# PSUM bank reallocation: one attention-output accumulator bank instead of two, a fourth auxiliary bank, and a rescheduled Z split

A Trainium2 kernel in raw Bass, reviewed for correctness before it was run.

## The reference

~~~python
import numpy as np
import jax
import jax.numpy as jnp
def _softmax(x, axis=-1):
    return jax.nn.softmax(x, axis=axis)
def _gelu(x):
    return jax.nn.gelu(x, approximate=True)
def _silu(x):
    return jax.nn.silu(x)
def _sigmoid(x):
    return jax.nn.sigmoid(x)
def _layernorm(x, axis=-1, eps=1e-05):
    m = jnp.mean(x, axis=axis, keepdims=True)
    v = jnp.var(x, axis=axis, keepdims=True)
    return (x - m) / jnp.sqrt(v + eps)
def _scatter_add(tgt, idx, src, axis=0):
    return tgt.at[idx].add(src)
def _segment_sum(src, seg, n):
    return jax.ops.segment_sum(src, seg, n)
kernel_name = 'mk_recurrent_d1_jaxref_r8_f07194'
def setup_inputs(seed: int=0):
    np.random.seed(seed)
    _w = jnp.asarray
    def _L0_attn_setup():
        import jax, jax.numpy as jnp
        import numpy as np
        key = jax.random.key(seed)
        ks = jax.random.split(key, 5)
        B, S, D = (1, 512, 256)
        H, Dh = (16, 128)
        scale = 1.0 / np.sqrt(D).astype(np.float32)
        return {'x': jax.random.normal(ks[0], (B, S, D), dtype=jnp.float32), 'W_K': jax.random.normal(ks[1], (H, Dh, D), dtype=jnp.float32) * scale, 'W_Q': jax.random.normal(ks[2], (H, Dh, D), dtype=jnp.float32) * scale, 'W_V': jax.random.normal(ks[3], (H, Dh, D), dtype=jnp.float32) * scale, 'W_O': jax.random.normal(ks[4], (D, H * Dh), dtype=jnp.float32) * scale}
    _L0_attn_in = _L0_attn_setup()
    def _L0_ffn_setup():
        import jax, jax.numpy as jnp
        import numpy as np
        B_, S, D = (4, 512, 256)
        OUT = 256
        E, R = (8, 16)
        ALPHA = 32.0
        SCALING = ALPHA / R
        key = jax.random.key(seed)
        ks = jax.random.split(key, 6)
        x = jax.random.normal(ks[0], (B_, S, D), dtype=jnp.float32)
        W_base = jax.random.normal(ks[1], (OUT, D), dtype=jnp.float32) * D ** (-0.5)
        b_base = jax.random.normal(ks[2], (OUT,), dtype=jnp.float32) * 0.01
        router_W = jax.random.normal(ks[3], (E, D), dtype=jnp.float32) * D ** (-0.5)
        A = jax.random.normal(ks[4], (E, R, D), dtype=jnp.float32) * D ** (-0.5)
        Bw = jax.random.normal(ks[5], (E, OUT, R), dtype=jnp.float32) * 0.02
        return {'x': x, 'W_base': W_base, 'b_base': b_base, 'router_W': router_W, 'A': A, 'Bw': Bw}
    _L0_ffn_in = _L0_ffn_setup()
    _d = {'L0_attn_x': _L0_attn_in['x'], 'L0_attn_W_K': _L0_attn_in['W_K'], 'L0_attn_W_Q': _L0_attn_in['W_Q'], 'L0_attn_W_V': _L0_attn_in['W_V'], 'L0_attn_W_O': _L0_attn_in['W_O'], 'L0_ffn_W_base': _L0_ffn_in['W_base'], 'L0_ffn_b_base': _L0_ffn_in['b_base'], 'L0_ffn_router_W': _L0_ffn_in['router_W'], 'L0_ffn_A': _L0_ffn_in['A'], 'L0_ffn_Bw': _L0_ffn_in['Bw']}
    _x0 = _d['L0_attn_x']
    _d['L0_attn_x'] = jax.random.normal(jax.random.fold_in(jax.random.key(seed), 1), (1, 2048, 256), dtype=_x0.dtype)
    del _x0
    return _d
def reference(L0_attn_x, L0_attn_W_K, L0_attn_W_Q, L0_attn_W_V, L0_attn_W_O, L0_ffn_W_base, L0_ffn_b_base, L0_ffn_router_W, L0_ffn_A, L0_ffn_Bw):
    def _L0_attn_ref(x, W_K, W_Q, W_V, W_O):
        import jax, jax.numpy as jnp
        import numpy as np
        b, pos, d_model = x.shape
        d_head = W_K.shape[1]
        k = jnp.einsum('ihd,bpd->biph', W_K, x)
        q = jnp.einsum('ihd,bpd->biph', W_Q, x)
        v = jnp.einsum('ihd,bpd->biph', W_V, x)
        scores = jnp.einsum('biph,biqh->biqp', k, q)
        mask = jnp.tril(jnp.ones((pos, pos), dtype=x.dtype))
        masked = scores * mask - jnp.float32(10000000000.0) * (1.0 - mask)
        attn = jax.nn.softmax(masked / jnp.sqrt(jnp.float32(d_head)), axis=-1)
        z = jnp.einsum('biqp,biph->biqh', attn, v)
        z_flat = jnp.transpose(z, (0, 2, 1, 3)).reshape(b, pos, -1)
        out = jnp.einsum('df,bqf->bqd', W_O, z_flat)
        return out
    def _L0_ffn_ref(x, W_base, b_base, router_W, A, Bw):
        import jax, jax.numpy as jnp
        import numpy as np
        B_, S, D = (4, 512, 256)
        OUT = 256
        E, R = (8, 16)
        ALPHA = 32.0
        SCALING = ALPHA / R
        base_out = jnp.einsum('bsd,od->bso', x, W_base) + b_base
        logits = jnp.einsum('bsd,ed->bse', jax.lax.stop_gradient(x), router_W)
        routing_probs = jax.nn.softmax(logits, axis=-1)
        expert_idx = jnp.argmax(routing_probs, axis=-1)
        onehot = jax.nn.one_hot(expert_idx, E, dtype=x.dtype)
        h = jnp.einsum('bsd,erd->bser', x, A)
        h = h * onehot[..., None]
        delta = jnp.einsum('bser,eor->bso', h, Bw)
        return base_out + delta * SCALING
    x = L0_attn_x
    xn = _layernorm(x, axis=-1)
    s = _L0_attn_ref(xn, L0_attn_W_K, L0_attn_W_Q, L0_attn_W_V, L0_attn_W_O)
    g = _silu(_L0_ffn_ref(xn, L0_ffn_W_base, L0_ffn_b_base, L0_ffn_router_W, L0_ffn_A, L0_ffn_Bw))
    x = x + s * g
    return x
_drawn_inputs = setup_inputs
def setup_inputs(seed=0):
    import zlib
    import numpy as np
    out = dict(_drawn_inputs(seed))
    spreads = {}
    factors = {'L0_ffn_b_base': 25.325}
    for name, (base, spread) in spreads.items():
        noise = np.random.default_rng([zlib.crc32(name.encode()), seed]).standard_normal(out[name].shape)
        drawn = base * np.exp(spread * noise) if base else spread * noise
        out[name] = jnp.asarray(drawn.astype(out[name].dtype))
    for name, factor in factors.items():
        out[name] = (out[name] * factor).astype(out[name].dtype)
    return out
~~~

## The kernel before

This version passed the check below.

~~~python
from collections import namedtuple
from contextlib import ExitStack
import concourse.bass as bass
from concourse import mybir
ALU = mybir.AluOpType
ACT = mybir.ActivationFunctionType
AX = mybir.AxisListType.X
F32 = mybir.dt.float32
F32R = mybir.dt.float32r
BF16 = mybir.dt.bfloat16
P = 128
TB = 4
BW = TB * P
LAG = 3
PROBS = LAG + 1
SCORE_BANKS = 3
SEED_AHEAD = 2
ORDER_LAG = 6
AUX_BANKS = 3
MASKED = -1.0e10
SCALING = 2.0
EPS = 1e-5
Score = namedtuple("Score", "n head g kt")
Value = namedtuple("Value", "n head g kt")
RowMax = namedtuple("RowMax", "aux head g q c last")
Project = namedtuple("Project", "aux ev which head b")
ProjectV = namedtuple("ProjectV", "aux ev pair b half")
SplitZ = namedtuple("SplitZ", "gi")
Sums = namedtuple("Sums", "aux gi")
Out = namedtuple("Out", "aux gi half")
Normed = namedtuple("Normed", "aux ev c b")
Base = namedtuple("Base", "b")
def number(kinds):
    plan, aux, ev = [], 0, 0
    for kind, args in kinds:
        if kind in (Normed, Project, ProjectV):
            plan.append(kind(aux, ev, *args))
            ev += 1
        elif kind in (RowMax, Sums, Out):
            plan.append(kind(aux, *args))
        else:
            plan.append(kind(*args))
            continue
        aux += 1
    return plan, aux, ev
def row_maxes(head, g, blocks=None):
    return [(RowMax, (head, g, q, c)) for c in (range(g + 1) if blocks is None else blocks) for q in range(TB)]
def mark_last(kinds):
    left = {}
    for kind, args in kinds:
        if kind is RowMax:
            left[args[:2]] = left.get(args[:2], 0) + 1
    whole = {args[:2] for kind, args in kinds if kind is RowMax and args[3] == args[1]}
    marked = []
    for kind, args in kinds:
        if kind is RowMax:
            left[args[:2]] -= 1
            args += (left[args[:2]] == 0 and args[:2] in whole,)
        marked.append((kind, args))
    return marked
def start_jobs(NB):
    kinds = [(Normed, (c, b)) for b in range(NB) for c in range(2)]
    kinds += [(Project, (w, 0, b)) for b in range(2) for w in "kq"] + [(Project, ("q", 0, 2))]
    return kinds + row_maxes(0, 0) + row_maxes(0, 1) + row_maxes(0, 2, (0, 1))
SCHEDULE = (
    "w V10 Pk02 V00 w M0202 Pk03 V01 w z7 | s7 | Pq03 | o70 M0222 v | v o71 M0311 | v M0212 S0 | M0232 v M0313 "
    "M0321 | v V11 M0333 V21 v Z0 | M0320 v M0332 | M0330 M0301 | O00 v v M0302 M0303 | v O01 M0322 | v M0300 | "
    "M0331 v M0310 Pk10 Pq11 | | v V20 v | M0323 M1120 | v M0312 v Pk11 | | S1 v Pq10 | M1131 v | M1010 Z1 M1020 "
    "v | v v O10 | V31 v | | v M1000 O11 v | v M1110 | M1121 S2 | Z2 v | V30 M1111 v Pq12 | M1130 v M1201 | v "
    "M1100 | M1030 v | v | M1101 v M1200 | O20 Pk12 v | M1220 v M1210 | M1232 M1212 M1222 v v M1230 v | O21 | "
    "M1202 Pq13 | v M1211 v S3 | M1322 | v M1310 Z3 M1221 | v | v O30 O31 | M1231 M1312 v | M1301 S4 v Z4 M1300 | "
    "v v Pk13 | M1321 Pk21 | M1311 v | v | M1332 v O40 | v M1302 | O41 M1330 v | v M1303 M1313 | M1331 v | M1333 "
    "v M1320 v M1323 | Pq21 v | | Pk20 v | v S5 | Z5 v M2121 | v | M2101 v Pq20 v | v | M2010 O50 O51 M2000 | v "
    "Pq22 | M2030 v | v M2020 | v v M2201 Z6 | M2120 v | S6 | M2221 v M2211 | M2131 v v M2230 | M2100 v O60 M2200 "
    "| M2210 v M2220 | O61 v | M2111 | M2110 v M2130 | v M2231 "
)
AFTER_LAST = "w w w z7 s7 o70 o71"
def plan_program(PAIRS, NB):
    steps = [(h, g, kt) for h in range(2 * PAIRS) for g in range(NB) for kt in range(TB * (g + 1))]
    listed = SCHEDULE.split("|")
    tiles, groups = len(steps) // PAIRS, 2 * NB
    assert NB == 4 and len(listed) == tiles
    kinds, values = start_jobs(NB), iter(range(len(steps)))
    def follow(codes, i):
        for code in codes.split():
            what, digits = code[0], tuple(int(digit) for digit in code[1:] if digit.isdigit())
            if what in "wzso" and i == 0:
                continue
            if what in "vw":
                m = next(values)
                kinds.append((Value, (m, *steps[m])))
            elif what in "ZSOzso":
                gi = (i if what.isupper() else i - 1) * groups + digits[0]
                kinds.append(({"Z": SplitZ, "S": Sums, "O": Out}[what.upper()], (gi, *digits[1:])))
            elif what == "V":
                kinds.append((ProjectV, (i, *digits)))
            elif 2 * i + digits[0] < 2 * PAIRS:
                head = 2 * i + digits[0]
                which = (code[1], head) if what == "P" else (head,)
                kinds.append(({"P": Project, "M": RowMax}[what], (*which, *digits[1:])))
    for n, step in enumerate(steps):
        kinds.append((Score, (n, *step)))
        follow(listed[n % tiles], n // tiles)
    follow(AFTER_LAST, PAIRS)
    assert next(values, None) is None
    kinds.insert(kinds.index((Sums, (groups * PAIRS - 1,))), (Base, (0,)))
    return number(mark_last(kinds))
def attention_layer(nc, x, wqk, wv, wo, ffn_w, lora_b, bias, out):
    S, D = x.shape[1], x.shape[2]
    DC = D // P
    NT, NB = S // P, S // BW
    H = wqk.shape[1]
    PAIRS = H // 2
    E = 8
    R = lora_b.shape[0] // E
    FW = D + E + E * R
    SCALE = float(P) ** -0.5
    assert DC == 2 and NT == TB * NB and H % 2 == 0 and E * R == P
    plan, AUX_JOBS, _ = plan_program(PAIRS, NB)
    TILES = 2 * TB * NB * (NB + 1) // 2
    GROUPS = 2 * NB
    with ExitStack() as ctx:
        def sb(name, shape, dt=F32):
            return ctx.enter_context(nc.sbuf_tensor(name, shape, dt))
        def sem(name):
            return ctx.enter_context(nc.semaphore(name))
        xT_hi, xT_lo = (sb(f"xT_{s}", [P, DC, S], F32R) for s in ("hi", "lo"))
        kT_hi, kT_lo = (sb(f"kT_{s}", [P, 6, BW], F32R) for s in ("hi", "lo"))
        qT_hi, qT_lo = (sb(f"qT_{s}", [P, NB, BW], F32R) for s in ("hi", "lo"))
        v_hi, v_lo = (sb(f"v_{s}", [P, NT, 2 * P], F32R) for s in ("hi", "lo"))
        probs = sb("probs", [P, PROBS, BW])
        p_hi, p_lo = (sb(f"p_{s}", [P, PROBS, BW], F32R) for s in ("hi", "lo"))
        z_hi, z_lo = (sb(f"z_{s}", [P, BW], F32R) for s in ("hi", "lo"))
        colsum = sb("colsum", [P, 2, BW])
        partmax = sb("partmax", [P, NB, TB, NB])
        rowmax = sb("rowmax", [P, NB, TB])
        spread = sb("spread", [P, 2, BW])
        maxrow = sb("maxrow", [P, NB, BW])
        sums = sb("sums", [P, 2, TB])
        rinv = sb("rinv", [P, 2, TB])
        acc = sb("acc", [P, NT, D])
        wraw = sb("wraw", [P, 3, BW])
        wqk_hi, wqk_lo = (sb(f"wqk_{s}", [P, 2, 2, DC, P], F32R) for s in ("hi", "lo"))
        wv_hi, wv_lo = (sb(f"wv_{s}", [P, DC, 2 * P], F32R) for s in ("hi", "lo"))
        wo_hi, wo_lo = (sb(f"wo_{s}", [P, 2, D], F32R) for s in ("hi", "lo"))
        ident = sb("ident", [P, P])
        ident_bf = sb("ident_bf", [P, P], BF16)
        mask_bf = sb("mask_bf", [P, P], BF16)
        mask_rows = sb("mask_rows", [P, BW])
        zeros = sb("zeros", [P, P])
        wait_slot = sb("wait_slot", [P, AUX_BANKS])
        ones = sb("ones", [P, P])
        ones_r = sb("ones_r", [P, P], F32R)
        stats = sb("stats", [P, NT, 6])
        moments = sb("moments", [P, NT, 2])
        rstd = sb("rstd", [P, 6, NT])
        rank = sb("rank", [P, TB, E])
        route = sb("route", [P, 6, TB, E])
        routed = sb("routed", [P, TB, E * R])
        rT_hi, rT_lo = (sb(f"rT_{s}", [P, TB, P], F32R) for s in ("hi", "lo"))
        gate = sb("gate", [P, 2, TB, D])
        masked_row = gate[:, :, :, :].rearrange("p a t d -> p (a t d)")[:, 0:AUX_BANKS * BW]\
            .rearrange("p (k n) -> p k n", k=AUX_BANKS)
        ps = ctx.enter_context(nc.psum_tensor("ps", [P, 8, BW], F32))
        st = [ps[:, k, :] for k in range(SCORE_BANKS)]
        zb = [ps[:, SCORE_BANKS + k, :] for k in range(2)]
        aux = [ps[:, SCORE_BANKS + 2 + k, :] for k in range(AUX_BANKS)]
        max_dram = nc.dram_tensor("max_dram", (H * NB, BW), F32, kind="Internal").ap()
        x_in = [sem(f"x_in{b}") for b in range(NB)]
        wqk_in, wv_in, wo_in = sem("wqk_in"), sem("wv_in"), sem("wo_in")
        weight_hi = sem("weight_hi")
        wqk_ready, wv_ready, wo_ready = sem("wqk_ready"), sem("wv_ready"), sem("wo_ready")
        consts = sem("consts")
        made = sem("made")
        moments_done = sem("moments_done")
        sqrt_done = sem("sqrt_done")
        normed = sem("normed")
        acc_clear = sem("acc_clear")
        aux_full = sem("aux_full")
        aux_hi = sem("aux_hi")
        aux_free = sem("aux_free")
        max_ready = sem("max_ready")
        max_out = sem("max_out")
        max_spread = [sem(f"max_spread{k}") for k in range(2)]
        max_ordered = sem("max_ordered")
        bits_set = sem("bits_set")
        seeded = sem("seeded")
        scores_ready = sem("scores_ready")
        probs_ready = sem("probs_ready")
        hi_ready = sem("hi_ready")
        lo_ready = sem("lo_ready")
        sum_done = sem("sum_done")
        rinv_ready = sem("rinv_ready")
        z_full = sem("z_full")
        z_hi_ready, z_lo_ready = sem("z_hi_ready"), sem("z_lo_ready")
        ffn_in = sem("ffn_in")
        ffn_w_ready = sem("ffn_w_ready")
        base_full = sem("base_full")
        routing = sem("routing")
        routed_ready = sem("routed_ready")
        routedT = sem("routedT")
        routedT_hi, routedT_lo = sem("routedT_hi"), sem("routedT_lo")
        lora_done = sem("lora_done")
        gated = sem("gated")
        x_again = [sem(f"x_again{k}") for k in range(2)]
        attended = sem("attended")
        result = sem("result")
        stored = sem("stored")
        def k_slot(head, b):
            return NB + b if head % 2 and b < 2 else b
        scores = [job for job in plan if isinstance(job, Score)]
        first_tile = {job.head * NB + job.g: job.n for job in scores if job.kt == 0}
        max_blocks = [job.head * NB + job.g for job in plan if isinstance(job, RowMax) and job.last]
        order_at, tile = [], 0
        for job in plan:
            if isinstance(job, Score):
                tile = job.n + 1
            elif isinstance(job, RowMax) and job.last:
                order_at.append(tile and min(tile - 1 + ORDER_LAG, first_tile[job.head * NB + job.g] - SEED_AHEAD))
        def columns(t):
            return P * (t.kt % TB) if t.kt // TB == t.g else 0
        def tiles_until(gi):
            return gi // GROUPS * TILES + sum(TB * (k % NB + 1) for k in range(gi % GROUPS + 1))
        def mm3(dst, w_hi, w_lo, m_hi, m_lo, first=True, last=True, seed=False):
            nc.tensor.matmul(dst, w_hi, m_hi, start=first, stop=False, skip_group_check=seed)
            nc.tensor.matmul(dst, w_hi, m_lo, start=False, stop=False, skip_group_check=seed)
            return nc.tensor.matmul(dst, w_lo, m_hi, start=False, stop=last, skip_group_check=seed)
        def ffn_banks(b):
            return ps[:, TB * (b % 2):TB * (b % 2 + 1), :]
        def routed_T(b):
            return ffn_banks(b + 1)[:, TB - 1, :].rearrange("p (t n) -> p t n", t=TB)
        def f32(ap):
            return ap.bitcast(F32)
        def evacuated(job):
            src = aux[job.aux % AUX_BANKS]
            if isinstance(job, Normed):
                cols = slice(job.b * BW, (job.b + 1) * BW)
                return src, xT_hi[:, job.c, cols], xT_lo[:, job.c, cols]
            if isinstance(job, ProjectV):
                t = TB * job.b + 2 * job.half
                return (src.rearrange("p (t n) -> p t n", t=2), v_hi[:, t:t + 2, :], v_lo[:, t:t + 2, :])
            hi, lo = (qT_hi, qT_lo) if job.which == "q" else (kT_hi, kT_lo)
            slot = job.b if job.which == "q" else k_slot(job.head, job.b)
            return src, hi[:, slot, :], lo[:, slot, :]
        block = ctx.enter_context(nc.Block())
        @block.sync
        def _(sp):
            xt = x[0].rearrange("(b t p) d -> b p t d", p=P, t=TB)
            for b in range(NB):
                sp.dma_start(acc[:, TB * b:TB * (b + 1), :], xt[b]).then_inc(x_in[b], 16)
                if b == 0:
                    sp.dma_start(wraw[:, 0, :], wqk[:, 0, :]).then_inc(wqk_in, 16)
                    sp.dma_start(wraw[:, 1, :], wv[:, 0, :]).then_inc(wv_in, 16)
                    sp.dma_start(wraw[:, 2, :], wo[:, 0, :]).then_inc(wo_in, 16)
            def weights(raw, src, nth, ready, count, arrived):
                sp.wait_ge(ready, count)
                sp.dma_start(wraw[:, raw, :], src[:, nth, :]).then_inc(arrived, 16)
            def ffn_weights():
                sp.wait_ge(wqk_ready, H)
                sp.wait_ge(wv_ready, PAIRS)
                sp.wait_ge(wo_ready, PAIRS)
                for c in range(DC):
                    sp.dma_start(wraw[:, c, 0:FW], ffn_w[:, c, :]).then_inc(ffn_in, 16)
                sp.dma_start(wraw[:, 2, 0:D], lora_b).then_inc(ffn_in, 16)
                sp.dma_start(wraw[:, 2, D:2 * D], bias.partition_broadcast(P)).then_inc(ffn_in, 16)
            blocks = 0
            for job in plan:
                if isinstance(job, RowMax) and job.last:
                    blocks += 1
                    row = max_dram[job.head * NB + job.g]
                    sp.wait_ge(max_ready, blocks)
                    sp.dma_start(row.rearrange("(p t) -> p t", t=TB), rowmax[:, job.g, :]).then_inc(max_out, 16)
                    sp.wait_ge(max_out, 16 * blocks)
                    k = (blocks - 1) % 2
                    if blocks > 2:
                        sp.wait_ge(max_ordered, blocks - 2)
                    sp.dma_start(spread[:, k, :], row.partition_broadcast(P)).then_inc(max_spread[k], 16)
                if not isinstance(job, Score):
                    continue
                i, at, last = job.n // TILES, job.n % TILES, job.n // TILES == PAIRS - 1
                if at == 0:
                    weights(0, wqk, 2 * i + 1, wqk_ready, 2 * i + 1, wqk_in)
                if at == 1 and not last:
                    weights(1, wv, i + 1, wv_ready, i + 1, wv_in)
                if at == 10 and not last:
                    weights(2, wo, i + 1, wo_ready, i + 1, wo_in)
                if at == 12 and not last:
                    weights(0, wqk, 2 * i + 2, wqk_ready, 2 * i + 2, wqk_in)
                if at == 12 and last:
                    ffn_weights()
            out_t = out[0].rearrange("(b t p) d -> b p t d", p=P, t=TB)
            sp.wait_ge(lo_ready, PAIRS * TILES)
            sp.wait_ge(sum_done, PAIRS * TILES)
            for b in range(NB):
                k = b % 2
                if b >= 2:
                    sp.wait_ge(result, b - 1)
                sp.dma_start(probs[:, 2 * k:2 * k + 2, :].rearrange("p a (t d) -> p (a t) d", d=D), xt[b])\
                  .then_inc(x_again[k], 16)
                if b:
                    sp.wait_ge(result, b)
                    sp.dma_start(out_t[b - 1], acc[:, TB * (b - 1):TB * b, :]).then_inc(stored, 16)
            sp.wait_ge(result, NB)
            sp.dma_start(out_t[NB - 1], acc[:, TB * (NB - 1):, :]).then_inc(stored, 16)
            sp.wait_ge(stored, 16 * NB)
        @block.gpsimd
        def _(pool):
            def split_weights(raw, hi, lo, arrived, count, nth, ready):
                pool.wait_ge(arrived, count)
                nc.gpsimd.tensor_tensor(hi, raw, zeros[:, 0:1].broadcast_to([P, raw.shape[-1]]), ALU.add)\
                  .then_inc(weight_hi, 1)
                pool.wait_ge(weight_hi, nth)
                nc.gpsimd.tensor_tensor(lo, raw, f32(hi), ALU.subtract).then_inc(ready, 1)
            def flat(t):
                return t.rearrange("p a b -> p (a b)") if len(t.shape) == 3 else t.rearrange("p a b c -> p (a b c)")
            nc.gpsimd.memset(ident[:, :], 0.0).then_inc(made, 1)
            nc.gpsimd.memset(ident_bf[:, :], 0.0).then_inc(made, 1)
            nc.gpsimd.memset(mask_bf[:, :], 0.0).then_inc(made, 1)
            nc.gpsimd.memset(mask_rows[:, :], 0.0).then_inc(made, 1)
            nc.gpsimd.memset(zeros[:, :], 0.0)
            nc.gpsimd.memset(ones[:, :], 1.0).then_inc(made, 1)
            for e in range(E):
                nc.gpsimd.memset(rank[:, :, e:e + 1], float(E - e))
            pool.wait_ge(made, 5)
            diagonal = dict(compare_op=ALU.not_equal, base=0, pattern=[[-1, P]], channel_multiplier=1)
            nc.gpsimd.affine_select(out=ident[:, :], in_=ident[:, :], fill=1.0, **diagonal)
            nc.gpsimd.affine_select(out=ident_bf[:, :], in_=ident_bf[:, :], fill=1.0, **diagonal)
            nc.gpsimd.affine_select(out=mask_bf[:, :], in_=mask_bf[:, :], compare_op=ALU.is_ge, fill=MASKED,
                                    base=0, pattern=[[1, P]], channel_multiplier=-1)
            nc.gpsimd.affine_select(out=mask_rows[:, BW - P:], in_=mask_rows[:, BW - P:], compare_op=ALU.is_ge,
                                    fill=MASKED, base=0, pattern=[[-1, P]], channel_multiplier=1)
            nc.gpsimd.tensor_copy(ones_r[:, :], ones[:, :]).then_inc(consts, 1)
            split_weights(wraw[:, 0, :], flat(wqk_hi[:, 0]), flat(wqk_lo[:, 0]), wqk_in, 16, 1, wqk_ready)
            split_weights(wraw[:, 1, :], flat(wv_hi[:, :, :]), flat(wv_lo[:, :, :]), wv_in, 16, 2, wv_ready)
            normed_jobs = sum(isinstance(job, Normed) for job in plan)
            pool.wait_ge(aux_full, normed_jobs)
            nc.gpsimd.memset(acc[:, :, :], 0.0).then_inc(acc_clear, 1)
            his = 2
            for job in plan:
                if not isinstance(job, Score):
                    continue
                n, c0 = job.n, columns(job)
                gi = job.head * NB + job.g
                total, tile = colsum[:, gi % 2, :], probs[:, n % PROBS, :]
                pool.wait_ge(probs_ready, n + 1)
                if job.kt == 0:
                    if job.g == 0:
                        nc.gpsimd.tensor_tensor(total[:, 0:P], tile[:, 0:P], zeros[:, :], ALU.add)
                elif job.kt == 1:
                    before = probs[:, (n - 1) % PROBS, :]
                    nc.gpsimd.tensor_tensor(total[:, c0:], before[:, c0:], tile[:, c0:], ALU.add)\
                      .then_inc(sum_done, 2)
                else:
                    pool.wait_ge(sum_done, n)
                    nc.gpsimd.tensor_tensor(total[:, c0:], total[:, c0:], tile[:, c0:], ALU.add)\
                      .then_inc(sum_done, 1)
                i, at, last = n // TILES, n % TILES, n // TILES == PAIRS - 1
                if at == 6:
                    split_weights(wraw[:, 2, :], flat(wo_hi[:, :, :]), flat(wo_lo[:, :, :]),
                                  wo_in, 16 * (i + 1), his + 1, wo_ready)
                    his += 1
                if at == 8:
                    split_weights(wraw[:, 0, :], flat(wqk_hi[:, 1]), flat(wqk_lo[:, 1]),
                                  wqk_in, 16 * (2 * i + 2), his + 1, wqk_ready)
                    his += 1
                if last:
                    for k, (step, raw, w_hi, w_lo) in enumerate((
                            (6, wraw[:, 0, 0:FW], flat(wqk_hi[:, 0])[:, 0:FW], flat(wqk_lo[:, 0])[:, 0:FW]),
                            (10, wraw[:, 2, 0:D], wv_hi[:, 0, :], wv_lo[:, 0, :]),
                            (14, wraw[:, 2, D:2 * D], wv_hi[:, 1, :], wv_lo[:, 1, :]),
                            (18, wraw[:, 1, 0:FW], flat(wqk_hi[:, 1])[:, 0:FW], flat(wqk_lo[:, 1])[:, 0:FW]))):
                        if at == TILES // 2 + step:
                            split_weights(raw, w_hi, w_lo, ffn_in, 64, his + 1, ffn_w_ready)
                            his += 1
                if at == TILES // 2 + 6 and not last:
                    split_weights(wraw[:, 0, :], flat(wqk_hi[:, 0]), flat(wqk_lo[:, 0]),
                                  wqk_in, 16 * (2 * i + 3), his + 1, wqk_ready)
                    his += 1
                if at == TILES // 2 + 14 and not last:
                    split_weights(wraw[:, 1, :], flat(wv_hi[:, :, :]), flat(wv_lo[:, :, :]),
                                  wv_in, 16 * (i + 2), his + 1, wv_ready)
                    his += 1
        @block.scalar
        def _(act):
            act.wait_ge(moments_done, 1)
            nc.scalar.activation(rstd[:, 1, :], rstd[:, 0, :], ACT.Sqrt).then_inc(sqrt_done, 1)
            def order_maxima(gi):
                block = max_blocks.index(gi)
                act.wait_ge(max_spread[block % 2], 16 * (block // 2 + 1))
                if gi >= NB:
                    act.wait_ge(seeded, tiles_until(gi - NB))
                nc.scalar.activation(maxrow[:, gi % NB, :].rearrange("p (t n) -> p t n", t=TB),
                                     spread[:, block % 2, :].rearrange("p (n t) -> p t n", t=TB),
                                     ACT.Copy, scale=-1.0).then_inc(max_ordered, 1)
            def seed(job):
                if job.n >= SCORE_BANKS:
                    act.wait_ge(hi_ready, job.n - SCORE_BANKS + 1)
                if job.kt == 0:
                    act.wait_ge(max_ordered, max_blocks.index(job.head * NB + job.g) + 1)
                c0 = columns(job)
                nc.scalar.activation(st[job.n % SCORE_BANKS][:, c0:], maxrow[:, job.g, c0:], ACT.Copy)\
                  .then_inc(seeded, 1)
            ordered = 0
            for job in plan:
                if isinstance(job, (Normed, Project, ProjectV)):
                    src, hi, _ = evacuated(job)
                    act.wait_ge(aux_full, job.aux + 1)
                    nc.scalar.activation(hi, src, ACT.Copy).then_inc(aux_hi, 1)
                elif isinstance(job, Score):
                    n, c0 = job.n, columns(job)
                    k = n % PROBS
                    while ordered < len(max_blocks) and order_at[ordered] <= n:
                        order_maxima(max_blocks[ordered])
                        ordered += 1
                    if n == 0:
                        act.wait_ge(bits_set, 1)
                        for ahead in scores[:SEED_AHEAD]:
                            seed(ahead)
                    act.wait_ge(scores_ready, n + 1)
                    if n >= PROBS:
                        act.wait_ge(sum_done, n - PROBS + 1)
                    src = st[n % SCORE_BANKS][:, c0:]
                    nc.scalar.activation(probs[:, k, c0:], src, ACT.Exp, scale=SCALE).then_inc(probs_ready, 1)
                    nc.scalar.activation(p_hi[:, k, c0:], src, ACT.Exp, scale=SCALE).then_inc(hi_ready, 1)
                    if n + SEED_AHEAD < len(scores):
                        seed(scores[n + SEED_AHEAD])
                elif isinstance(job, SplitZ):
                    act.wait_ge(z_full, job.gi + 1)
                    nc.scalar.activation(z_hi[:, :], zb[job.gi % 2], ACT.Copy).then_inc(z_hi_ready, 1)
            for b in range(NB):
                act.wait_ge(routedT, b + 1)
                nc.scalar.activation(rT_hi[:, :, :], routed_T(b), ACT.Copy).then_inc(routedT_hi, 1)
                act.wait_ge(lora_done, b + 1)
                if b >= 2:
                    act.wait_ge(attended, b - 1)
                nc.scalar.activation(gate[:, b % 2, :, :], ffn_banks(b)[:, :, 0:D], ACT.Silu).then_inc(gated, 1)
        @block.vector
        def _(dve):
            for b in range(NB):
                dve.wait_ge(x_in[b], 16)
                for t in range(TB * b, TB * (b + 1)):
                    op = nc.vector.bn_stats(stats[:, t, :], acc[:, t, :])
            op.then_inc(normed, 1)
            dve.wait_ge(normed, 1)
            for t in range(NT):
                op = nc.vector.bn_aggr(moments[:, t, :], stats[:, t, :])
            op.then_inc(normed, 1)
            dve.wait_ge(normed, 2)
            nc.vector.tensor_scalar(rstd[:, 0, :], moments[:, :, 1], EPS, None, ALU.add).then_inc(moments_done, 1)
            dve.wait_ge(sqrt_done, 1)
            r, v = rstd[:, 2, :], rstd[:, 0, :]
            nc.vector.reciprocal(r, rstd[:, 1, :]).then_inc(normed, 1)
            dve.wait_ge(normed, 3)
            nc.vector.tensor_tensor(rstd[:, 3, :], r, r, ALU.mult).then_inc(normed, 1)
            dve.wait_ge(normed, 4)
            nc.vector.scalar_tensor_tensor(rstd[:, 4, :], rstd[:, 3, :], -0.5, v, ALU.mult, ALU.mult)\
              .then_inc(normed, 1)
            dve.wait_ge(normed, 5)
            nc.vector.scalar_tensor_tensor(rstd[:, 5, :], rstd[:, 4, :], 1.5, r, ALU.add, ALU.mult)\
              .then_inc(normed, 1)
            dve.wait_ge(normed, 6)
            for t in range(NT):
                nc.vector.tensor_scalar(acc[:, t, :], acc[:, t, :], moments[:, t, 0:1], rstd[:, 5, t:t + 1],
                                        ALU.subtract, ALU.mult).then_inc(normed, 1)
            dve.wait_ge(consts, 1)
            def lo_part(n, c0):
                k = n % PROBS
                dve.wait_ge(hi_ready, n + 1)
                nc.vector.tensor_tensor(p_lo[:, k, c0:], probs[:, k, c0:], f32(p_hi[:, k, c0:]), ALU.subtract)\
                  .then_inc(lo_ready, 1)
            waiting = []
            for job in plan:
                if isinstance(job, (Normed, Project, ProjectV)):
                    src, hi, lo = evacuated(job)
                    dve.wait_ge(aux_hi, job.ev + 1)
                    nc.vector.tensor_tensor(lo, src, f32(hi), ALU.subtract).then_inc(aux_free, 1)
                elif isinstance(job, RowMax):
                    src = aux[job.aux % AUX_BANKS]
                    dst = partmax[:, job.g, job.q, job.c:job.c + 1]
                    dve.wait_ge(aux_full, job.aux + 1)
                    if job.c < job.g:
                        nc.vector.reduce_max(dst, src, axis=AX).then_inc(aux_free, 1)
                    else:
                        w = P * (job.q + 1)
                        k = job.aux % AUX_BANKS
                        nc.vector.memset(wait_slot[:, k:k + 1], 0.0)
                        nc.vector.tensor_tensor_reduce(
                            out=masked_row[:, k, 0:w], in0=src[:, 0:w], in1=mask_rows[:, BW - w:], scale=1.0,
                            scalar=-3.0e38, op0=ALU.add, op1=ALU.max, accum_out=dst).then_inc(aux_free, 1)
                    if job.last:
                        dve.wait_ge(aux_free, job.aux + 1)
                        nc.vector.reduce_max(rowmax[:, job.g, :], partmax[:, job.g, :, 0:job.g + 1],
                                             axis=AX).then_inc(max_ready, 1)
                elif isinstance(job, Score):
                    if waiting:
                        lo_part(*waiting.pop(0))
                    waiting.append((job.n, columns(job)))
                elif isinstance(job, Value):
                    while waiting and waiting[0][0] <= job.n:
                        lo_part(*waiting.pop(0))
                elif isinstance(job, SplitZ):
                    dve.wait_ge(z_hi_ready, job.gi + 1)
                    nc.vector.tensor_tensor(z_lo[:, :], zb[job.gi % 2], f32(z_hi[:, :]), ALU.subtract)\
                      .then_inc(z_lo_ready, 1)
                elif isinstance(job, Sums):
                    dve.wait_ge(aux_full, job.aux + 1)
                    nc.vector.reduce_sum(sums[:, job.gi % 2, :],
                                         aux[job.aux % AUX_BANKS].rearrange("p (t n) -> p t n", t=TB), axis=AX)\
                      .then_inc(aux_free, 1)
                    dve.wait_ge(aux_free, job.aux + 1)
                    nc.vector.reciprocal(rinv[:, job.gi % 2, :], sums[:, job.gi % 2, :]).then_inc(rinv_ready, 1)
                elif isinstance(job, Out):
                    dve.wait_ge(aux_full, job.aux + 1)
                    if job.half == 0:
                        dve.wait_ge(rinv_ready, job.gi + 1)
                    if job.gi == 0:
                        dve.wait_ge(acc_clear, 1)
                    for k in range(2):
                        q = 2 * job.half + k
                        dst = acc[:, TB * (job.gi % NB) + q, :]
                        op = nc.vector.scalar_tensor_tensor(
                            dst, aux[job.aux % AUX_BANKS][:, k * D:(k + 1) * D],
                            rinv[:, job.gi % 2, q:q + 1], dst, ALU.mult, ALU.add)
                    op.then_inc(aux_free, 1)
            def bcast(ap, k):
                return ap[:, :, None].broadcast_to([P, TB, k])
            def route_block(b):
                dve.wait_ge(base_full, b + 1)
                banks, step = ffn_banks(b), 5 * b
                logits = banks[:, :, D:D + E]
                def chain(op):
                    nonlocal step
                    step += 1
                    op.then_inc(routing, 1)
                    dve.wait_ge(routing, step)
                chain(nc.vector.reduce_max(route[:, 0, :, 0], logits, axis=AX))
                chain(nc.vector.tensor_tensor(route[:, 1], logits, bcast(route[:, 0, :, 0], E), ALU.is_equal))
                chain(nc.vector.tensor_tensor(route[:, 2], route[:, 1], rank[:, :, :], ALU.mult))
                chain(nc.vector.reduce_max(route[:, 3, :, 0], route[:, 2], axis=AX))
                chain(nc.vector.tensor_tensor(route[:, 4], route[:, 2], bcast(route[:, 3, :, 0], E), ALU.is_equal))
                for t in range(TB):
                    op = nc.vector.scalar_tensor_tensor(
                        routed[:, t, :].rearrange("p (e r) -> p e r", e=E),
                        banks[:, t, D + E:FW].rearrange("p (e r) -> p e r", e=E), SCALING,
                        route[:, 4, t, :][:, :, None].broadcast_to([P, E, R]), ALU.mult, ALU.mult)
                op.then_inc(routed_ready, 1)
            route_block(0)
            for b in range(NB):
                dve.wait_ge(routedT_hi, b + 1)
                nc.vector.tensor_tensor(rT_lo[:, :, :], routed_T(b), f32(rT_hi[:, :, :]), ALU.subtract)\
                  .then_inc(routedT_lo, 1)
                if b + 1 < NB:
                    route_block(b + 1)
                dve.wait_ge(gated, b + 1)
                k, a = b % 2, acc[:, TB * b:TB * (b + 1), :]
                dve.wait_ge(aux_free, AUX_JOBS)
                nc.vector.tensor_tensor(a, a, gate[:, k, :, :], ALU.mult).then_inc(attended, 1)
                dve.wait_ge(attended, b + 1)
                dve.wait_ge(x_again[k], 16 * (b // 2 + 1))
                nc.vector.tensor_tensor(a, a, probs[:, 2 * k:2 * k + 2, :].rearrange("p a (t d) -> p (a t) d", d=D),
                                        ALU.add).then_inc(result, 1)
        @block.tensor
        def _(pe):
            pe.wait_ge(consts, 1)
            for bank in st:
                for q in range(TB):
                    op = nc.tensor.matmul(bank[:, q * P:(q + 1) * P], ones_r[:, :], ones_r[:, :], start=q == 0,
                                          stop=True, skip_group_check=True)
            op.then_inc(bits_set, 1)
            def base(b, tiles):
                for t in tiles:
                    tok = TB * b + t
                    tile = slice(tok * P, (tok + 1) * P)
                    for c in range(DC):
                        w_hi, w_lo = (w[:, c].rearrange("p a b c -> p (a b c)")[:, 0:FW] for w in (wqk_hi, wqk_lo))
                        op = mm3(ffn_banks(b)[:, t, 0:FW], xT_hi[:, c, tile], xT_lo[:, c, tile], w_hi, w_lo,
                                 c == 0, c == DC - 1)
                    for w in (wv_hi, wv_lo):
                        op = nc.tensor.matmul(ffn_banks(b)[:, t, 0:D], ones_r[0:1, :], w[0:1, 1, :],
                                              start=False, stop=True, skip_group_check=True)
                if t == TB - 1:
                    op.then_inc(base_full, 1)
            made = {}
            for job in plan:
                if hasattr(job, "aux"):
                    dst = aux[job.aux % AUX_BANKS]
                    if job.aux >= AUX_BANKS:
                        pe.wait_ge(aux_free, job.aux - AUX_BANKS + 1)
                if isinstance(job, Normed):
                    for t in range(TB):
                        tok = TB * job.b + t
                        pe.wait_ge(normed, 6 + tok + 1)
                        op = nc.tensor.transpose(dst[:, t * P:(t + 1) * P],
                                                 acc[:, tok, job.c * P:(job.c + 1) * P], ident[:, :])
                    op.then_inc(aux_full, 1)
                    made["x", job.b] = job.aux
                elif isinstance(job, Project):
                    pe.wait_ge(wqk_ready, job.head + 1)
                    if job.head == 0:
                        pe.wait_ge(aux_free, made["x", job.b] + 1)
                    w, par = "qk".index(job.which), job.head % 2
                    cols = slice(job.b * BW, (job.b + 1) * BW)
                    for c in range(DC):
                        op = mm3(dst, wqk_hi[:, par, w, c, :], wqk_lo[:, par, w, c, :],
                                 xT_hi[:, c, cols], xT_lo[:, c, cols], c == 0, c == DC - 1)
                    op.then_inc(aux_full, 1)
                    made[job.which, job.head, job.b] = job.aux
                elif isinstance(job, ProjectV):
                    pe.wait_ge(wv_ready, job.pair + 1)
                    for t in range(2):
                        tok = TB * job.b + 2 * job.half + t
                        tile = slice(tok * P, (tok + 1) * P)
                        for c in range(DC):
                            op = mm3(dst[:, t * 2 * P:(t + 1) * 2 * P], xT_hi[:, c, tile], xT_lo[:, c, tile],
                                     wv_hi[:, c, :], wv_lo[:, c, :], c == 0, c == DC - 1)
                    op.then_inc(aux_full, 1)
                    made["v", job.pair, job.b] = job.aux
                elif isinstance(job, RowMax):
                    if (job.head, job.g, job.c) not in made:
                        made[job.head, job.g, job.c] = job.aux
                        pe.wait_ge(aux_free, max(made["q", job.head, job.g], made["k", job.head, job.c]) + 1)
                    w = P * (job.q + 1) if job.c == job.g else BW
                    nc.tensor.matmul(dst[:, 0:w], qT_hi[:, job.g, job.q * P:(job.q + 1) * P],
                                     kT_hi[:, k_slot(job.head, job.c), 0:w], start=True, stop=True)\
                      .then_inc(aux_full, 1)
                elif isinstance(job, Score):
                    n, c0 = job.n, columns(job)
                    pe.wait_ge(seeded, n + 1)
                    dst = st[n % SCORE_BANKS][:, c0:]
                    slot, tile = k_slot(job.head, job.kt // TB), slice(P * (job.kt % TB), P * (job.kt % TB + 1))
                    op = mm3(dst, kT_hi[:, slot, tile], kT_lo[:, slot, tile], qT_hi[:, job.g, c0:],
                             qT_lo[:, job.g, c0:], False, True, seed=True)
                    if job.kt // TB == job.g:
                        op = nc.tensor.matmul(dst[:, 0:P], ident_bf[:, :], mask_bf[:, :], start=False, stop=True,
                                              skip_group_check=True)
                    op.then_inc(scores_ready, 1)
                elif isinstance(job, Value):
                    n, c0 = job.n, columns(job)
                    gi, k = job.head * NB + job.g, n % PROBS
                    if job.head % 2 == 0 and job.kt == TB * job.g:
                        pe.wait_ge(aux_free, made["v", job.head // 2, job.kt // TB] + 1)
                    pe.wait_ge(lo_ready, n + 1)
                    dst = zb[gi % 2][:, c0:]
                    cols = slice(P * (job.head % 2), P * (job.head % 2 + 1))
                    op = mm3(dst, v_hi[:, job.kt, cols], v_lo[:, job.kt, cols], p_hi[:, k, c0:],
                             p_lo[:, k, c0:], job.kt == 0, job.kt == TB * (job.g + 1) - 1)
                    if job.kt == TB * (job.g + 1) - 1:
                        op.then_inc(z_full, 1)
                elif isinstance(job, Base):
                    pe.wait_ge(ffn_w_ready, DC + 2)
                    pe.wait_ge(hi_ready, PAIRS * TILES)
                    base(job.b, range(TB))
                elif isinstance(job, Sums):
                    pe.wait_ge(sum_done, tiles_until(job.gi))
                    for q in range(TB):
                        op = nc.tensor.transpose(dst[:, q * P:(q + 1) * P], colsum[:, job.gi % 2, q * P:(q + 1) * P],
                                                 ident[:, :])
                    op.then_inc(aux_full, 1)
                elif isinstance(job, Out):
                    pe.wait_ge(wo_ready, job.gi // GROUPS + 1)
                    pe.wait_ge(z_lo_ready, job.gi + 1)
                    for k in range(2):
                        tile = slice((2 * job.half + k) * P, (2 * job.half + k + 1) * P)
                        op = mm3(dst[:, k * D:(k + 1) * D], z_hi[:, tile], z_lo[:, tile],
                                 wo_hi[:, job.gi % GROUPS // NB, :], wo_lo[:, job.gi % GROUPS // NB, :])
                    op.then_inc(aux_full, 1)
            pe.wait_ge(aux_free, AUX_JOBS)
            for b in range(NB):
                if b:
                    pe.wait_ge(gated, b)
                if b + 1 < NB:
                    base(b + 1, (0, 1))
                pe.wait_ge(routed_ready, b + 1)
                for t in range(TB):
                    op = nc.tensor.transpose(routed_T(b)[:, t, :], routed[:, t, :], ident[:, :])
                op.then_inc(routedT, 1)
                if b + 1 < NB:
                    base(b + 1, (2,))
                pe.wait_ge(routedT_lo, b + 1)
                for t in range(TB):
                    dst = ffn_banks(b)[:, t, 0:D]
                    for k, (a, w) in enumerate(((rT_hi, wv_hi), (rT_hi, wv_lo), (rT_lo, wv_hi))):
                        op = nc.tensor.matmul(dst, a[:, t, :], w[:, 0, :], start=False, stop=k == 2,
                                              skip_group_check=True)
                op.then_inc(lora_done, 1)
                if b + 1 < NB:
                    base(b + 1, (3,))
def kernel(L0_attn_x, L0_attn_W_K, L0_attn_W_Q, L0_attn_W_V, L0_attn_W_O, L0_ffn_W_base, L0_ffn_b_base,
           L0_ffn_router_W, L0_ffn_A, L0_ffn_Bw):
    import numpy as np
    import concourse.bacc as bacc
    from concourse.bass_utils import run_bass_kernel_spmd
    f = np.ascontiguousarray
    x = f(np.asarray(L0_attn_x))
    H, Dh, D = L0_attn_W_Q.shape
    DC = D // 128
    def chunked(w):
        w = np.asarray(w)
        w = w.reshape(w.shape[:-1] + (DC, 128))
        return np.moveaxis(w, (-1, -2), (0, -2))
    wqk = f(np.stack([chunked(L0_attn_W_Q), chunked(L0_attn_W_K)], axis=2)).reshape(128, H, 2 * DC * Dh)
    wv = chunked(np.asarray(L0_attn_W_V).reshape(H // 2, 2 * Dh, D))
    wv = f(wv).reshape(128, H // 2, DC * 2 * Dh)
    wo = f(np.asarray(L0_attn_W_O).reshape(D, H, Dh).transpose(2, 1, 0)).reshape(Dh, H // 2, 2 * D)
    E, R, _ = L0_ffn_A.shape
    ffn_w = np.concatenate([np.asarray(L0_ffn_W_base), np.asarray(L0_ffn_router_W),
                            np.asarray(L0_ffn_A).reshape(E * R, D)], axis=0)
    ffn_w = f(chunked(ffn_w))
    lora_b = f(np.asarray(L0_ffn_Bw).transpose(0, 2, 1)).reshape(E * R, D)
    arrays = {"x": x, "wqk": wqk, "wv": wv, "wo": wo, "ffn_w": ffn_w, "lora_b": lora_b,
              "bias": f(np.asarray(L0_ffn_b_base))}
    nc = bacc.Bacc("TRN2", target_bir_lowering=False, num_devices=1)
    args = [nc.dram_tensor(f"{n}_dram", a.shape, mybir.dt.from_np(a.dtype), kind="ExternalInput").ap()
            for n, a in arrays.items()]
    out = nc.dram_tensor("out_dram", x.shape, mybir.dt.from_np(x.dtype), kind="ExternalOutput").ap()
    attention_layer(nc, *args, out)
    r = run_bass_kernel_spmd(nc, [{f"{n}_dram": a for n, a in arrays.items()}], core_ids=[0])
    return r.results[0]["out_dram"]
~~~

## The change

The kernel gives the auxiliary jobs (projections, row maxima, sums, output projections) a fourth PSUM bank, so that the tensor engine can run one job further ahead of evacuation. The bank comes from the attention-value accumulator, which drops from two alternating banks to one. Each `SplitZ` now stands directly after the last value tile of its group in the schedule. The tensor engine waits on `z_lo_ready` before a group's first value matmul, so the single bank is drained before it is restarted.

~~~diff
--- before.py
+++ after.py
@@ -15,9 +15,9 @@
 PROBS = LAG + 1
 SCORE_BANKS = 3
 SEED_AHEAD = 2
 ORDER_LAG = 6
-AUX_BANKS = 3
+AUX_BANKS = 4
 MASKED = -1.0e10
 SCALING = 2.0
 EPS = 1e-5
 Score = namedtuple("Score", "n head g kt")
@@ -62,18 +62,18 @@
     kinds = [(Normed, (c, b)) for b in range(NB) for c in range(2)]
     kinds += [(Project, (w, 0, b)) for b in range(2) for w in "kq"] + [(Project, ("q", 0, 2))]
     return kinds + row_maxes(0, 0) + row_maxes(0, 1) + row_maxes(0, 2, (0, 1))
 SCHEDULE = (
-    "w V10 Pk02 V00 w M0202 Pk03 V01 w z7 | s7 | Pq03 | o70 M0222 v | v o71 M0311 | v M0212 S0 | M0232 v M0313 "
-    "M0321 | v V11 M0333 V21 v Z0 | M0320 v M0332 | M0330 M0301 | O00 v v M0302 M0303 | v O01 M0322 | v M0300 | "
-    "M0331 v M0310 Pk10 Pq11 | | v V20 v | M0323 M1120 | v M0312 v Pk11 | | S1 v Pq10 | M1131 v | M1010 Z1 M1020 "
-    "v | v v O10 | V31 v | | v M1000 O11 v | v M1110 | M1121 S2 | Z2 v | V30 M1111 v Pq12 | M1130 v M1201 | v "
+    "w V10 Pk02 V00 w M0202 Pk03 V01 w z7 | s7 | Pq03 | o70 M0222 v | v o71 M0311 | v M0212 S0 | M0232 v Z0 M0313 "
+    "M0321 | v V11 M0333 V21 v | M0320 v M0332 | M0330 M0301 | O00 v v M0302 M0303 | v O01 M0322 | v M0300 | "
+    "M0331 v Z1 M0310 Pk10 Pq11 | | v V20 v | M0323 M1120 | v M0312 v Pk11 | | S1 v Pq10 | M1131 v | M1010 M1020 "
+    "v | v v O10 | V31 v | | v M1000 O11 v Z2 | v M1110 | M1121 S2 | v | V30 M1111 v Pq12 | M1130 v M1201 | v "
     "M1100 | M1030 v | v | M1101 v M1200 | O20 Pk12 v | M1220 v M1210 | M1232 M1212 M1222 v v M1230 v | O21 | "
-    "M1202 Pq13 | v M1211 v S3 | M1322 | v M1310 Z3 M1221 | v | v O30 O31 | M1231 M1312 v | M1301 S4 v Z4 M1300 | "
-    "v v Pk13 | M1321 Pk21 | M1311 v | v | M1332 v O40 | v M1302 | O41 M1330 v | v M1303 M1313 | M1331 v | M1333 "
-    "v M1320 v M1323 | Pq21 v | | Pk20 v | v S5 | Z5 v M2121 | v | M2101 v Pq20 v | v | M2010 O50 O51 M2000 | v "
-    "Pq22 | M2030 v | v M2020 | v v M2201 Z6 | M2120 v | S6 | M2221 v M2211 | M2131 v v M2230 | M2100 v O60 M2200 "
-    "| M2210 v M2220 | O61 v | M2111 | M2110 v M2130 | v M2231 "
+    "M1202 Pq13 | v M1211 v S3 | M1322 | v Z3 M1310 M1221 | v | v O30 O31 | M1231 M1312 v | M1301 S4 v Z4 M1300 | "
+    "v v Pk13 | M1321 Pk21 | M1311 v | v | M1332 v O40 | v M1302 | O41 M1330 v | v Z5 M1303 M1313 | M1331 v | "
+    "M1333 v M1320 v M1323 | Pq21 v | | Pk20 v | v S5 | v M2121 | v | M2101 v Pq20 v | v | M2010 O50 O51 M2000 | "
+    "v Z6 Pq22 | M2030 v | v M2020 | v v M2201 | M2120 v | S6 | M2221 v M2211 | M2131 v v M2230 | M2100 v O60 "
+    "M2200 | M2210 v M2220 | O61 v | M2111 | M2110 v M2130 | v M2231 "
 )
 AFTER_LAST = "w w w z7 s7 o70 o71"
 def plan_program(PAIRS, NB):
     steps = [(h, g, kt) for h in range(2 * PAIRS) for g in range(NB) for kt in range(TB * (g + 1))]
@@ -162,10 +162,10 @@
         masked_row = gate[:, :, :, :].rearrange("p a t d -> p (a t d)")[:, 0:AUX_BANKS * BW]\
             .rearrange("p (k n) -> p k n", k=AUX_BANKS)
         ps = ctx.enter_context(nc.psum_tensor("ps", [P, 8, BW], F32))
         st = [ps[:, k, :] for k in range(SCORE_BANKS)]
-        zb = [ps[:, SCORE_BANKS + k, :] for k in range(2)]
-        aux = [ps[:, SCORE_BANKS + 2 + k, :] for k in range(AUX_BANKS)]
+        zb = ps[:, SCORE_BANKS, :]
+        aux = [ps[:, SCORE_BANKS + 1 + k, :] for k in range(AUX_BANKS)]
         max_dram = nc.dram_tensor("max_dram", (H * NB, BW), F32, kind="Internal").ap()
         x_in = [sem(f"x_in{b}") for b in range(NB)]
         wqk_in, wv_in, wo_in = sem("wqk_in"), sem("wv_in"), sem("wo_in")
         weight_hi = sem("weight_hi")
@@ -425,9 +425,9 @@
                     if n + SEED_AHEAD < len(scores):
                         seed(scores[n + SEED_AHEAD])
                 elif isinstance(job, SplitZ):
                     act.wait_ge(z_full, job.gi + 1)
-                    nc.scalar.activation(z_hi[:, :], zb[job.gi % 2], ACT.Copy).then_inc(z_hi_ready, 1)
+                    nc.scalar.activation(z_hi[:, :], zb, ACT.Copy).then_inc(z_hi_ready, 1)
             for b in range(NB):
                 act.wait_ge(routedT, b + 1)
                 nc.scalar.activation(rT_hi[:, :, :], routed_T(b), ACT.Copy).then_inc(routedT_hi, 1)
                 act.wait_ge(lora_done, b + 1)
@@ -499,9 +499,9 @@
                     while waiting and waiting[0][0] <= job.n:
                         lo_part(*waiting.pop(0))
                 elif isinstance(job, SplitZ):
                     dve.wait_ge(z_hi_ready, job.gi + 1)
-                    nc.vector.tensor_tensor(z_lo[:, :], zb[job.gi % 2], f32(z_hi[:, :]), ALU.subtract)\
+                    nc.vector.tensor_tensor(z_lo[:, :], zb, f32(z_hi[:, :]), ALU.subtract)\
                       .then_inc(z_lo_ready, 1)
                 elif isinstance(job, Sums):
                     dve.wait_ge(aux_full, job.aux + 1)
                     nc.vector.reduce_sum(sums[:, job.gi % 2, :],
@@ -639,9 +639,11 @@
                     gi, k = job.head * NB + job.g, n % PROBS
                     if job.head % 2 == 0 and job.kt == TB * job.g:
                         pe.wait_ge(aux_free, made["v", job.head // 2, job.kt // TB] + 1)
                     pe.wait_ge(lo_ready, n + 1)
-                    dst = zb[gi % 2][:, c0:]
+                    if job.kt == 0 and gi:
+                        pe.wait_ge(z_lo_ready, gi)
+                    dst = zb[:, c0:]
                     cols = slice(P * (job.head % 2), P * (job.head % 2 + 1))
                     op = mm3(dst, v_hi[:, job.kt, cols], v_lo[:, job.kt, cols], p_hi[:, k, c0:],
                              p_lo[:, k, c0:], job.kt == 0, job.kt == TB * (job.g + 1) - 1)
                     if job.kt == TB * (job.g + 1) - 1:
~~~

## The check

The check is the build for the chip, then a run in the instruction-level simulator with its race detector on. The run must end, and the outputs must be finite and agree with the reference within bounds. The ways it can end:

A. it passes
B. a data race: two accesses to the same memory (SBUF, PSUM or DRAM) that nothing orders, a PSUM bank conflict among them
C. a semaphore race: a wait that different increments can meet, or an increment or clear that is not ordered with a wait and can change what the wait sees
D. deadlock or hang: instructions wait on each other for ever, whether the build finds the cycle, the simulator stops, or the run times out
E. NaN or inf turns up in an output or on the way
F. wrong values: finite, but they differ from the reference by more than the check allows
G. a read of memory that was never written or still holds another tile's data, or an access out of bounds
H. the build refuses the kernel: no space, an operand or instruction that the hardware rules do not allow, or a check of the builder such as low-precision accumulation
I. the chip stops the program with an error

## The review, before the run

**Bank map.** Banks 0-2 stay with scores, bank 3 is now the only `zb`, and banks 4-7 are `aux`. Before, `zb` was banks 3 and 4 and `aux` was 5-7. `ffn_banks(b)` is unchanged: banks 0-3 for even b, 4-7 for odd b.

**`zb` between groups: safe.** The first Value of group gi runs `pe.wait_ge(z_lo_ready, gi)`. DVE raises that count after its own read of `zb`, and that read followed ACT's through `z_hi_ready`. `start=True` at kt 0 then restarts the whole bank.

**Deadlock from the new wait: none found.** Groups end at values 4, 12, 24, 40, 44, 52, 64 and 80 of a pair. Counting `v` in the new SCHEDULE, Z0 follows v4, Z1 v12, Z2 v24, Z3 v40, Z4 v44, Z5 v52 and Z6 v64. z7 follows the third `w`. Each split precedes the next group's first Value in plan order. The list still has 80 entries and 77 `v` plus 3 `w`.

**`z_hi`/`z_lo` reuse: safe.** ACT rewrites `z_hi` after `z_full` gi+1, so Out(gi-1) must precede the last Value of gi on PE. O01 is before v12, O11 before v24, O21 before v40, O31 before v44, O41 before v52, O51 before v64, and o71 before v4.

**Four aux banks: safe.** PE waits for `job.aux - AUX_BANKS + 1`, and DVE raises `aux_free` once per job in plan order. `masked_row` needs 4 × 512 = 2048 floats and `gate` holds 2 × 4 × 256 = 2048. `wait_slot` is sized by the same constant. Reuse of a `masked_row` slot is covered by the same `aux_free`/`aux_full` chain. `gate` itself is first written after `aux_free` reaches AUX_JOBS. Projection slots are still rewritten only after PE's in-order `aux_full`.

**Tail of the attention program: least trusted.** `AFTER_LAST` is `"w w w z7 s7 o70 o71"`, and `Base(0)` is inserted just before the last `Sums`. The plan therefore ends `w w w z7 Base s7 o70 o71`. `SplitZ` is no PE job, so PE goes straight from the last Value of gi = 63 into `base(0, range(TB))`.

That call writes `ffn_banks(0)`, banks 0 to 3. Its t = 3 tile goes to `ps[:, 3, 0:392]` with `start=True`. Its only waits are `pe.wait_ge(ffn_w_ready, DC + 2)` and `pe.wait_ge(hi_ready, PAIRS * TILES)`. The second protects the score banks, and neither depends on the z split.

In the old layout group 63 lay in `zb[63 % 2]`, which is bank 4. Bank 3 held group 62, whose readers were already proven done by O60/O61 waiting on `z_lo_ready`. So `Base(0)` needed no wait there.

Now bank 3 holds group 63. ACT reads it for `z_hi` and DVE reads it for `z_lo` after `z_full` = 64, while PE may already be writing base tile 3 there. The new guard covers only a Value with kt 0, and no group 64 exists. Out(63) does wait for `z_lo_ready` 64, but it stands after Base.

In time, tiles 0-2 put 24 matmuls ahead of the bank-3 write. The two 512-column reads take roughly 0.6 µs each, so the values may well survive. No semaphore makes that so. The Trainium skill's "PSUM — Partial Sum Buffer" says PE writes and ACT or DVE reads of one bank and quadrant must be kept apart by semaphores, because the hardware does not arbitrate. The race detector should report this pair. A `pe.wait_ge(z_lo_ready, GROUPS * PAIRS)` before `base` would close it.

**Later FFN blocks: safe.** `base(1)` writes banks 4-7 after `pe.wait_ge(aux_free, AUX_JOBS)`. `routed_T` keeps its old ordering.

**Numerics, shapes, space.** The arithmetic is unchanged and SBUF grows by one column.

Chances: A 7%, B 85%, C 1%, D 2%, E 1%, F 2%, G 1%, H 1%, I 0%.

Forecast: B

## The result

The version failed with a data race.

~~~text
PsumBankConflict: PSUM bank conflict (core 0): PE WRITE(ps) and the earlier Activation READ(ps) both use PSUM bank 3, partitions 0-31, and nothing orders them: the earlier instruction is Activation instruction #2249 and engine PE is only synchronized with Activation instructions through #2248. Two engines may not access one 2048-byte PSUM bank within the same 32-partition quadrant at the same time, reads included and whether or not their bytes overlap (here partitions 0-127 on Activation and 0-127 on PE): the bank is one single-ported RAM per partition and the hardware does not arbitrate. On trn2 the NEFF runs to completion and NRT reports TRAINIUM_NC_ERROR_TYPE_PSUM_COLLISION (NRT_EXEC_COMPLETED_WITH_ERR, code 1004), a colliding read can return corrupted data and a colliding Activation or DVE write is mostly dropped; measured for every pairing of a PE write, an Activation read or write and a DVE read or write in one block, clean across quadrants and across banks. Order the two with a semaphore wait, or put them on different banks. (neuron-cc's scheduler fences such pairs, in a pass concourse does not run; Tile serializes the accesses to each PSUM bank.)
Prior Instruction I-6996 : ACT Activation wait:S[z_full]>=64 out=[dt.float32r@z_hi_set:[[512, 128], [1, 512]]] in=[dt.float32@ps_set+1536:[[4096, 128], [1, 512]], 0, 1, 0] func=ActivationFunctionType.Copy  update:S[z_hi_ready]++1
Current Instruction I-21812 :  PE Matmult out=[dt.float32@ps_set+1536:[[4096, 128], [1, 392]]] in=[dt.float32r@wqk_hi_set:[[1024, 128], [1, 392]], dt.float32r@xT_hi_set+384:[[4096, 128], [1, 128]]] start_tensor_calc=True stop_tensor_calc=False tile_size=(128, 128) tile_position=(0, 0) 
~~~

## The repair

A later version passed the same check. Against the failing version:

~~~diff
--- before.py
+++ after.py
@@ -63,16 +63,16 @@
     kinds += [(Project, (w, 0, b)) for b in range(2) for w in "kq"] + [(Project, ("q", 0, 2))]
     return kinds + row_maxes(0, 0) + row_maxes(0, 1) + row_maxes(0, 2, (0, 1))
 SCHEDULE = (
-    "w V10 Pk02 V00 w M0202 Pk03 V01 w z7 | s7 | Pq03 | o70 M0222 v | v o71 M0311 | v M0212 S0 | M0232 v Z0 M0313 "
-    "M0321 | v V11 M0333 V21 v | M0320 v M0332 | M0330 M0301 | O00 v v M0302 M0303 | v O01 M0322 | v M0300 | "
-    "M0331 v Z1 M0310 Pk10 Pq11 | | v V20 v | M0323 M1120 | v M0312 v Pk11 | | S1 v Pq10 | M1131 v | M1010 M1020 "
-    "v | v v O10 | V31 v | | v M1000 O11 v Z2 | v M1110 | M1121 S2 | v | V30 M1111 v Pq12 | M1130 v M1201 | v "
-    "M1100 | M1030 v | v | M1101 v M1200 | O20 Pk12 v | M1220 v M1210 | M1232 M1212 M1222 v v M1230 v | O21 | "
-    "M1202 Pq13 | v M1211 v S3 | M1322 | v Z3 M1310 M1221 | v | v O30 O31 | M1231 M1312 v | M1301 S4 v Z4 M1300 | "
-    "v v Pk13 | M1321 Pk21 | M1311 v | v | M1332 v O40 | v M1302 | O41 M1330 v | v Z5 M1303 M1313 | M1331 v | "
-    "M1333 v M1320 v M1323 | Pq21 v | | Pk20 v | v S5 | v M2121 | v | M2101 v Pq20 v | v | M2010 O50 O51 M2000 | "
-    "v Z6 Pq22 | M2030 v | v M2020 | v v M2201 | M2120 v | S6 | M2221 v M2211 | M2131 v v M2230 | M2100 v O60 "
-    "M2200 | M2210 v M2220 | O61 v | M2111 | M2110 v M2130 | v M2231 "
+    "Pk02 V11 V01 V00 w Pk03 w M0202 w z7 | M0222 s7 | Pq03 o70 | v | M0311 M0333 v | o71 v S0 v | M0212 M0232 Z0 "
+    "V21 M0313 M0301 M0321 | v V10 v | | M0332 M0312 M0330 v V20 | v | O00 O01 M0302 v v | v | v M0320 Pq11 M0310 "
+    "Z1 Pk11 | Pk10 | M0322 M0300 v M0323 v M0331 | v M0303 | V30 v | | v Pq10 | v | M1010 M1131 v v M1111 | v "
+    "M1020 V31 | S1 | O10 v | M1120 v O11 v Z2 | Pq12 v | M1130 | M1110 v M1121 | v M1000 | v S2 | v M1201 | "
+    "M1101 M1030 v | M1200 v | M1210 v | v M1100 M1231 Pk12 v | v M1232 M1202 | M1220 | v O20 | v Pq13 | S3 M1222 "
+    "v v | O21 | M1230 v Z3 M1212 M1310 M1221 | M1311 v | v M1211 | v O30 O31 | v M1302 Z4 | S4 M1312 Pk13 v | "
+    "M1322 M1301 v v M1300 | O40 | v O41 v | M1323 | M1333 Pk21 v | v M1303 M1321 v | Z5 Pq21 M1332 | M1320 M1330 "
+    "v | M1331 v M1313 v | M2101 | Pk20 v Pq20 v | v | v | M2010 S5 | v | v O50 | v v | O51 M2121 | M2120 v Z6 | "
+    "M2020 M2030 Pq22 v | v v | M2111 M2210 v M2201 | M2000 v S6 | v M2100 | v O60 | M2110 M2211 | v M2221 | v | "
+    "v M2230 O61 | v v M2220 | | M2130 M2231 v M2131 M2200 "
 )
 AFTER_LAST = "w w w z7 s7 o70 o71"
 def plan_program(PAIRS, NB):
@@ -651,6 +651,7 @@
                 elif isinstance(job, Base):
                     pe.wait_ge(ffn_w_ready, DC + 2)
                     pe.wait_ge(hi_ready, PAIRS * TILES)
+                    pe.wait_ge(z_lo_ready, PAIRS * GROUPS)
                     base(job.b, range(TB))
                 elif isinstance(job, Sums):
                     pe.wait_ge(sum_done, tiles_until(job.gi))
~~~

## Which parts matter

Each of these was run through the same check:

- only the part of the repair at lines 66 to 75 (from `"w V10 Pk02 V00 w M0202 Pk03 V01 w z7 | s7 | Pq03 | o70 M0222 v | v o7`) of the failing version: failed with a data race, as before
- only the part of the repair at lines 654 to 654 (from `base(job.b, range(TB))`) of the failing version: passed the check

## Why

The fault is a missing wait at the end of the attention program. It appears because the change moves the value accumulator to `zb = ps[:, SCORE_BANKS, :]`, which is bank 3.

`plan_program` inserts `Base(0)` just before the last `Sums`, so the plan ends `w w w z7 Base s7 o70 o71`. The tensor engine has no branch for `SplitZ`. After the last Value of gi = 63 it therefore goes straight on to `base(job.b, range(TB))`. `ffn_banks(0)` covers banks 0 to 3, and its tile t = 3 lies in bank 3.

The message matches this number by number.
- The earlier instruction waits `S[z_full]>=64`. That is `act.wait_ge(z_full, job.gi + 1)` with gi = 63, the copy from `zb` into `z_hi`.
- The PE instruction writes at `ps_set+1536`, and 1536 = 3 × 512, which is bank 3. It covers 392 columns, and FW = 256 + 8 + 128 = 392.
- Its `xT_hi_set+384` is token tile 3, c = 0, and `start_tensor_calc=True` marks the first matmul of that tile.

Before it, Base waits only on `ffn_w_ready` and on `hi_ready` at PAIRS * TILES. The second count covers ACT through its last Exp into `p_hi`. The copy is the next ACT instruction, so "synchronized with Activation instructions through #2248" against #2249 fits. That #2248 is that Exp is read from the code.

The new guard `pe.wait_ge(z_lo_ready, gi)` stands only in the Value branch at kt 0, and no group follows 63. Out(63) waits for 64 but stands after Base.

In the old layout gi = 63 used `zb[63 % 2]`, bank 4. Bank 3 held gi = 62, and Out(62), ahead of Base, had already waited for its split.

The repair line is `pe.wait_ge(z_lo_ready, PAIRS * GROUPS)` before `base`. DVE raises that count to 64 after its own read of `zb`, and it makes that read after `z_hi_ready`, so the one wait covers both readers. The runs of parts decide: this line alone passed, while the rewritten SCHEDULE alone failed with a data race as before. The line is a real ordering and so a cure. The SCHEDULE rewrite has nothing to do with the fault.

DVE's read for `z_lo` was equally unordered by the code, though the tool stopped at ACT's read. The evidence does not show whether the two accesses overlapped in simulated time or whether any value was wrong.

## On a chip

It can do harm on a chip: the Trainium skill's "PSUM — Partial Sum Buffer" measures a TensorE write against a ScalarE or VectorE read of one bank and quadrant as a `PSUM_COLLISION` error with status 1004 and mostly wrong read data, and the tool message names the same error and says that a colliding read can return corrupted data. By the code the damaged value would be z of group 63, which goes into the last 512 output rows. Nothing shown settles whether the accesses would overlap in time there, since 24 matmuls for tiles 0 to 2 come before the bank-3 write.

## The review in hindsight

The review was right in letter and in place. The deciding step was to follow the freed and moved banks past the Value jobs to the next writer of bank 3. It noted that `SplitZ` is no PE job, so "PE goes straight from the last Value of gi = 63 into `base(0, range(TB))`", and that neither of Base's two waits "depends on the z split". Setting this against the old layout, where group 63 lay in bank 4, explained why the same Base code had been safe. It also named the wait that closes the gap, and that line alone passed the check. Its guess that the values may survive is neither confirmed nor refuted by the run.

## What to carry to other kernels

When PSUM banks are reassigned, list every reader and writer of each bank through all aliases, later phases included, and check each handover again. A guard placed at the next reuse by the same kind of job does not protect the last use, whose successor may be another phase. A wait that was needless under the old map, because the last user lay in a different bank, can become necessary under the new one. Order by bank and quadrant with a semaphore raised by the last reader, and check that every other reader and writer of the old use is ordered before that one.
